# A change to a kernel

A Trainium2 kernel in raw Bass. Each change is traced through the code before it is run; then its result is given, and at the end why.

## The inputs

The reference program's inputs, by name, type and shape:

~~~text
x: float32 [128, 32, 128]
ctx_1024: float32 [128, 257, 128]
mask_BxSxS2_ik1: int32 [128, 32, 257]
L0_xattn_Wq: float32 [128, 128]
L0_xattn_bq: float32 [128]
L0_xattn_Wk: float32 [128, 128]
L0_xattn_bk: float32 [128]
L0_xattn_Wv: float32 [128, 128]
L0_xattn_bv: float32 [128]
L0_xattn_Wo: float32 [128, 128]
L0_xattn_bo: float32 [128]
L0_attn_w_q: float32 [128, 128]
L0_attn_w_k: float32 [128, 32]
L0_attn_w_v: float32 [128, 32]
L0_attn_w_o: float32 [128, 128]
L0_ffn_Wg: float32 [128, 8]
L0_ffn_W1: float32 [8, 128, 256]
L0_ffn_W2: float32 [8, 256, 128]
~~~

## The kernel

This version passes the check below. Parts that the changes do not touch are left out, as marked.

~~~python
from contextlib import ExitStack
import numpy as np
import concourse.bass as bass
from concourse import mybir
F32 = mybir.dt.float32
I32 = mybir.dt.int32
F32R = mybir.dt.float32r
BF16 = mybir.dt.bfloat16
ALU = mybir.AluOpType
ACT = mybir.ActivationFunctionType
AX_X = mybir.AxisListType.X
P = 128
HD = 8
NG = 4
SQ = 32
BT = P // SQ
BIG = float(2.0 ** 100)
EPS = 1e-5
def shape_constants(B, S):
    c = np.arange(P)
    one = np.float32
    out = {}
# ... lines 23 to 38 left out
_CONSTS = ["ident", "headmask", "rope", "same_expert", "earlier_tile", "rank", "head16", "same_query"]
def perceiver_block(nc, x, ctx_in, mask, Wq, bq, Wk, bk, Wv, bv, Wo, bo,
                    w_q, w_k, w_v, w_o, Wg, W1, W2,
                    c_ident, c_head, c_rope, c_same, c_earlier, c_rank, c_head16, c_query, out):
    NB, S, D = x.shape
    S2 = ctx_in.shape[1]
    T = NB * S
    NT = T // P
    KC = (S2 - 1) // P
    E, F = Wg.shape[1], W1.shape[2]
    FC = F // P
    CAP = max(1, T // E)
    assert (D, S, NB % BT, S2 - KC * P, E) == (P, SQ, 0, 1, 8)
    SCALE = 1.0 / float(np.sqrt(np.float32(HD)))
    HALVES = NT // 16
    NP = NB // 2
    KEYS = KC * P
    with ExitStack() as ctx:
        def sb(name, shape, dt=F32):
            return ctx.enter_context(nc.sbuf_tensor(name, shape, dt))
        def sem(name):
            return ctx.enter_context(nc.semaphore(name))
        banks01 = [ctx.enter_context(nc.psum_tensor(f"bank{i}", [P, 512], F32)) for i in range(2)]
        EB = ctx.enter_context(nc.psum_tensor("energy", [P, NG, 512], F32))
        banks67 = [ctx.enter_context(nc.psum_tensor(f"bank{i}", [P, 512], F32)) for i in (6, 7)]
        psum = [banks01[0][:, :], banks01[1][:, :]] + [EB[:, k, :] for k in range(NG)] \
# ... lines 65 to 69 left out
        earlier = sb("earlier", [P, P])
# ... lines 71 to 77 left out
        SEL_Q = sb("SEL_Q", [P, P], BF16)
        bias = sb("bias", [P, 3])
        brow = sb("brow", [1, P])
        BROW = sb("BROW", [P, P])
# ... lines 82 to 89 left out
        X = sb("X", [P, NT, P])
        QT = sb("QT", [P, T])
        OT = sb("OT", [P, T])
# ... lines 93 to 97 left out
        STAT = sb("STAT", [P, NT, BT, 2, NG])
        ML = sb("ML", [P, NT], I32)
        MLB = sb("MLB", [P, NT])
        VL = sb("VL", [P, P])
# ... lines 102 to 104 left out
        KB = sb("KB", [P, 4, BT, NG, SQ])
        VB = sb("VB", [P, 4, BT, NG, HD])
# ... lines 107 to 110 left out
        def sbc(name, shape, dt=F32):
            return cross.enter_context(nc.sbuf_tensor(name, shape, dt))
        KLT = sbc("KLT", [P, NB])
        KLB = sbc("KLB", [P, NB, 16])
        DIFF = sbc("DIFF", [P, 2, 4, NT, NG])
        MIN = sbc("MIN", [P, 4, NT, NG])
        TOTAL = sbc("TOTAL", [P, 4, NT, NG])
        COEF = sbc("COEF", [P, 2, NT, 4 * NG])
        VLT = sbc("VLT", [P, NT, P])
        OC = sbc("OC", [P, 2, BT * P])
        CX = sbc("CX", [P, 4, 2, KEYS // 32, 32])
        MK = sbc("MK", [P, 4, 2, KEYS], I32)
        MZ = sbc("MZ", [P, 4, 2, KEYS], BF16)
        CT = sbc("CT", [P, 2, 2 * KEYS])
        KS = sbc("KS", [P, 2, 2 * KEYS])
        VT = sbc("VT", [P, 4, 2 * KEYS])
        QB = sbc("QB", [P, 2, BT, 4, SQ])
        PR = sbc("PR", [P, BT, NG, KEYS])
        PT = sbc("PT", [P, 2, 2, NG, KEYS])
# ... lines 130 to 132 left out
        XH = sb("XH", [P, T], F32R)
        XL = sb("XL", [P, T], F32R)
        QKR = sb("QKR", [P, 4, 2, P])
        QD = sb("QD", [P, 4, BT, 4, SQ])
        SP = sb("SP", [P, 4, BT, P])
        TQ = sb("TQ", [P, 4, 4, P])
        SX = sb("SX", [P, 4, 16, SQ])
# ... lines 140 to 142 left out
        SO = sb("SO", [P, 4, P])
        w1_s = sb("w1_s", [P, E, F])
        w2_s = sb("w2_s", [P, E, FC, P])
        SPREAD = TQ
        RTO = xg
        OTP = SX
        ELAST = DIFF[:, 1, :, :, :]
        CLAST = xt[:, 0, :]
        CLT = xt[:, 1, :]
        v_last = nc.dram_tensor("v_last", (NB, P), F32, kind="Internal").ap()
        assert NB == P
        PRB = sb("PRB", [P, NT, E])
        rmx = sb("rmx", [P, NT])
        PRT = sb("PRT", [P, HALVES, P])
# ... lines 157 to 163 left out
        SEL = sb("SEL", [P, NT, E])
        KEY = sb("KEY", [P, NT, E])
        RT = sb("RT", [P, NT, E])
        any_ = sb("any_", [P, NT])
        GATE = sb("GATE", [P, NT, E])
        HT = [[TQ[:, FC * k + j, :, :].rearrange("p w c -> p (w c)") for j in range(FC)] for k in range(2)]
        LATE = 3
        KEPT = [[OT[:, e * 512:(e + 1) * 512] for e in range(E)],
                [(KB if e < 4 else QD)[:, e % 4, :, :, :].rearrange("p b h q -> p (b h q)") for e in range(E)],
                [(SX if e < 4 else SP)[:, e % 4, :, :].rearrange("p b k -> p (b k)") for e in range(E)]]
        NLX = 4
# ... lines 175 to 200 left out
        ev_w = sem("ev_w")
        ev_t = sem("ev_t")
        ev_o = sem("ev_o")
        pe_o = sem("pe_o")
        pool_c = sem("pool_c")
        pool_o = sem("pool_o")
        pool_q = sem("pool_q")
        pool_m = sem("pool_m")
        dve_min = sem("dve_min")
        act_exp = sem("act_exp")
# ... lines 211 to 298 left out
        def wait_reuse(eng, s, v):
            if not (isinstance(v, int) and v <= 0):
                eng.wait_ge(s, v)
        def pair(i, r):
            return 4 * i + r, r % 4, 2 * i + r // 2
        def step_range(eng, step):
            for p in range(8):
                step(p // 4, p % 4)
            with eng.Fori(2, NP // 4 - 1) as i:
                for r in range(4):
                    step(i, r)
            for p in range(NP - 4, NP):
                step(p // 4, p % 4)
        def pipeline(eng, stages, n, width, lags):
            def step(t, j):
                for lag, body in stages:
                    if not isinstance(t, int) or 0 <= t - lag < n:
                        body(t - lag, (j - lag) % width)
# ... lines 317 to 325 left out
        def mm(o, l, r, start=True, stop=True):
            return nc.tensor.matmul(o, l, r, start=start, stop=stop, skip_group_check=True)
        def tr(o, i, n=P):
            return nc.tensor.transpose(o, i, ident[0:n, 0:n])
# ... lines 330 to 333 left out
        N_Q = 16 * (len(small_q) + 3 + 1)
        N_X = 16 * len(small_x)
        N_S = 16 * (len(small_s) + 1 + NG)
        @block.sync
        def _(sp):
# ... lines 339 to 343 left out
            def load_pair(p, k, first):
# ... lines 345 to 354 left out
                for e in range(2):
                    sp.dma_start(MK[:, k, e, :], mask[bass.ds(2 * p + e, 1), :, 0:KEYS]
                                 .broadcast_to([4, SQ, KEYS])).then_inc(ld_mask[k], 16)
            for p in range(4):
                load_pair(p, p, True)
# ... lines 360 to 372 left out
            with sp.Fori(1, NP // 4) as i:
                for k in range(4):
                    load_pair(i * 4 + k, k, False)
            sp.wait_ge(ev_o, NP)
            sp.dma_start(w1_s[:, :, :], W1.rearrange("e c f -> c e f")).then_inc(ld_ffn, 16)
            sp.dma_start(w2_s[:, :, :, :], W2.rearrange("e (j f) c -> f e j c", f=P)).then_inc(ld_ffn, 16)
            def store(g):
                sp.dma_start(out_tiles[:, bass.ds(g * 4, 4), :], X[:, bass.ds(g * 4, 4), :]).then_inc(st_out, 16)
            for g in range(LATE):
                sp.wait_ge(f_late, (g + 1) * (4 * E))
# ... lines 383 to 388 left out
        def _(act):
# ... lines 390 to 396 left out
            GX = NT // NLX // 4
            def root(u, h):
                if u % GX == 0:
                    act.wait_ge(n0_std, u // GX + 1)
                    part = std[:, u * 4:(u + GX) * 4]
                    nc.scalar.activation(part, part, ACT.Sqrt).then_inc(n0_rstd, 1)
            def evac_x(u, h):
                act.wait_ge(n0_tr, u + 1)
                wait_reuse(act, n0_q, u - 1)
                nc.scalar.activation(xg[:, h, :], psum[h][:, :], ACT.Copy).then_inc(n0_xt, 1)
            def evac_q(u, h):
                act.wait_ge(n0_q, u + 1)
                nc.scalar.activation(QT[:, bass.ds(u * 512, 512)], psum[2 + h][:, :], ACT.Identity,
                                     bias=qbias[:, :], scale=-SCALE).then_inc(n0_qt, 1)
            for u in range(NT // 4 + 1):
# ... lines 412 to 418 left out
            def evac_k(i, r):
                p, k, t = pair(i, r)
                act.wait_ge(pe_k, p + 1)
                wait_reuse(act, pe_s, p - 1)
                nc.scalar.activation(KS[:, k % 2, :], psum[0][:, :], ACT.Identity, bias=bias[:, 1:2])\
                    .then_inc(ev_k, 1)
            def evac_values(i, r):
                p, k, t = pair(i, r)
                act.wait_ge(pe_v, p + 1)
                wait_reuse(act, pe_o, 2 * p - 6)
                nc.scalar.activation(VT[:, k, :], psum[6], ACT.Copy).then_inc(ev_w, 1)
            def exponents(i, r, g):
                p, k, t = pair(i, r)
                act.wait_ge(dve_min, 4 * p + (g + 1))
                for e in range(2):
                    b = 2 * (k % 2) + e
                    nc.scalar.activation(PR[:, b, g, :], EB[:, g, e * KEYS:(e + 1) * KEYS], ACT.Exp,
                                         bias=STAT[:, bass.ds(t, 1), b, 1, g:g + 1].rearrange("p a g -> p (a g)"),
                                         scale=-1.0,
                                         accum_out=STAT[:, bass.ds(t, 1), b, 0, g:g + 1]
                                         .rearrange("p a g -> p (a g)")).then_inc(act_exp, 1)
            def evac_out(i, r):
                q, k, t = pair(i, r)
                act.wait_ge(pe_o, 2 * q + 2)
                if not (isinstance(q, int) and q < 4):
                    act.wait_ge(pool_o, t - 1)
                half = slice((k % 2) * 2 * P, (k % 2) * 2 * P + 2 * P)
                nc.scalar.activation(OC[:, (k // 2) % 2, half], psum[6][:, half], ACT.Copy).then_inc(ev_o, 1)
            def step(i, r):
                p, k, t = pair(i, r)
                start = isinstance(p, int)
                if not (start and not 1 <= p < NP - 1):
                    evac_k(i, r + 1)
                if not (start and p < 1):
                    evac_values(i, r)
                exponents(i, r, 0)
                exponents(i, r, 1)
                if not (start and p < 2):
                    evac_out(i, r - 2)
                exponents(i, r, 2)
                exponents(i, r, 3)
            nc.scalar.activation(warm[:, :], warm[:, :], ACT.Exp)
            evac_k(0, 0)
            evac_values(0, 0)
            evac_k(0, 1)
            act.wait_ge(vl_ok, 1)
            act.dma_start(v_last, VL[:, :]).then_inc(st_vl, 16)
            step_range(act, step)
            evac_out(NP // 4, -2)
            act.wait_ge(m_diff, 4)
            nc.scalar.activation(DIFF[:, :, :, :, :], DIFF[:, :, :, :, :], ACT.Exp).then_inc(m_exp, 1)
            evac_out(NP // 4, -1)
            def spread(u, j):
                if u % 2 == 0:
                    act.wait_ge(m_coef, u + 1)
                wait_reuse(act, pe_ra, u - 1)
                nc.scalar.activation(SPREAD[:, j, :, :].rearrange("p i (h d) -> p (i h) d", d=HD),
                                     COEF[:, 0, 4 * u:4 * u + 4, :].rearrange("p i (h a) -> p (i h) a", a=1)
                                     .broadcast_to([P, 64, HD]), ACT.Copy).then_inc(act_spread, 1)
            def evac_inverse(u, j):
                act.wait_ge(pe_ra, u + 1)
                wait_reuse(act, pool_t1, u - 1)
                nc.scalar.activation(RTO[:, j, :], psum[6 + j][:, :], ACT.Copy).then_inc(act_r, 1)
            for u in range(NT // 4 + 1):
                if u < NT // 4:
# ... lines 484 to 486 left out
            act.wait_ge(ld_ffn, 32)
            nc.scalar.activation(W1H[:, :, :], w1_s[:, :, :], ACT.Copy).then_inc(w1_h, 1)
            act.wait_ge(n1_std, 1)
            nc.scalar.activation(std[:, :], std[:, :], ACT.Sqrt).then_inc(n1_rstd, 1)
            nc.scalar.activation(warm[:, :], warm[:, :], ACT.Exp)
            def centre(t, j):
                wait_reuse(act, a_tr, t - 3)
                nc.scalar.activation(xn[:, 0, j, :], X[:, bass.ds(t, 1), :].rearrange("p a c -> p (a c)"), ACT.Identity,
                                     bias=shift[:, bass.ds(t, 1)], scale=rstd[:, bass.ds(t, 1)]).then_inc(a_xn, 1)
            def evac_xt(t, j):
                act.wait_ge(a_tr, t + 1)
                wait_reuse(act, a_v, t - 3)
                nc.scalar.activation(xt[:, j, :], psum[0][:, 0:P], ACT.Copy).then_inc(a_xt, 1)
            def exp_scores(t, j):
                act.wait_ge(a_sx, t + 1)
                nc.scalar.activation(SX[:, j, :, :], SX[:, j, :, :], ACT.Exp, scale=SCALE).then_inc(a_ex, 1)
            def evac_probs(t, j):
                act.wait_ge(a_pt, t + 1)
                wait_reuse(act, a_o, t - 3)
                nc.scalar.activation(SP[:, j, :, :].rearrange("p b k -> p (b k)"), psum[6][:, :],
                                     ACT.Copy).then_inc(a_sp, 1)
            def evac_o(t, j):
                act.wait_ge(a_o, t + 1)
                wait_reuse(act, a_wo, t - 3)
                nc.scalar.activation(SO[:, j, :], psum[7][:, 0:P], ACT.Copy).then_inc(a_so, 1)
            def own_values(t, j):
                act.wait_ge(a_v, t + 1)
                wait_reuse(act, a_o, t - 3)
                for g in range(NG):
                    rows = slice(g * 32, g * 32 + 32)
                    last = nc.scalar.activation(VB[rows, j, :, g, :],
                                                psum[1][rows, 0:P].rearrange("p (b k d) -> p b k d", b=BT, k=NG)
                                                [:, :, g, :], ACT.Copy)
                last.then_inc(a_vb, 1)
            def own_keys(t, j):
                act.wait_ge(a_qk, t + 1)
                wait_reuse(act, a_s, t - 3)
                for g in range(NG):
                    rows = slice(g * 32, g * 32 + 32)
                    last = nc.scalar.activation(KB[rows, j, :, g, :],
                                                QKR[rows, j, 1, :].rearrange("p (b k) -> p b k", b=BT), ACT.Copy)
                last.then_inc(a_kb, 1)
# ... lines 529 to 535 left out
            def evac_router(u, h):
                act.wait_ge(r_tr, u + 1)
                wait_reuse(act, r_lg, u - 1)
                wait_reuse(act, r_xl, u - 1)
                nc.scalar.activation(xg[:, h, :], psum[h][:, :], ACT.Copy).then_inc(r_xt, 1)
                nc.scalar.activation(XH[:, bass.ds(u * 512, 512)], psum[h][:, :], ACT.Copy).then_inc(r_xh, 1)
            pipeline(act, [(0, evac_router)], NT // 4, 2, 2)
            act.wait_ge(t_act, 1)
            nc.scalar.activation(PRB[:, :, :], PRB[:, :, :], ACT.Exp).then_inc(t_exp, 1)
            nc.scalar.activation(warm[:, :], warm[:, :], ACT.Gelu)
            def gelu(i, e):
                u = i * E + e
                for j in range(FC):
                    act.wait_ge(f_h, u * FC + (j + 1))
                    if j == 0 and not (isinstance(u, int) and u < 2):
                        act.wait_ge(f_y, u - 1)
                    nc.scalar.activation(HT[e % 2][j], psum[2 * (e % 2) + j][:, :], ACT.Gelu)\
                        .then_inc(f_g, 1)
            def keep(i, e):
                act.wait_ge(f_y, i * E + e + 1)
                nc.scalar.activation(KEPT[i][e], psum[4 + e % 2][:, :], ACT.Copy).then_inc(f_keep, 1)
            for u in range(LATE * E):
                gelu(u // E, u % E)
# ... lines 559 to 565 left out
        def _(pool):
# ... lines 567 to 574 left out
            def queries_by_head(t, k, first):
                if not first:
                    pool.wait_ge(pe_s, 2 * t - 2)
                nc.gpsimd.tensor_tensor(
                    QB[:, k, :, :, :],
                    QT[:, bass.ds(t * P, P)].rearrange("p (b a q) -> p b a q", b=BT, a=1).broadcast_to([P, BT, 4, SQ]),
                    headmask[:, :].rearrange("p (a h c) -> p a h c", a=1, c=1).broadcast_to([P, BT, 4, SQ]),
                    ALU.mult).then_inc(pool_q, 1)
            def masked_keys(k):
                nc.gpsimd.tensor_scalar(MZ[:, k, :, :], MK[:, k, :, :], 0.0, None, ALU.is_equal).then_inc(pool_m, 1)
            def keep_own(t, k):
                pool.wait_ge(ev_o, 2 * t + 2)
                own = OC[:, k, :].rearrange("p (b h q) -> p b h q", b=BT, h=4)
                nc.gpsimd.tensor_tensor(
                    own, own, headmask[:, :].rearrange("p (a h c) -> p a h c", a=1, c=1).broadcast_to([P, BT, 4, SQ]),
                    ALU.mult).then_inc(pool_c, 1)
                pool.wait_ge(pool_c, 2 * t + 1)
                nc.gpsimd.tensor_tensor(own[:, :, 0:2], own[:, :, 0:2], own[:, :, 2:4], ALU.add).then_inc(pool_c, 1)
                pool.wait_ge(pool_c, 2 * t + 2)
                nc.gpsimd.tensor_tensor(OT[:, bass.ds(t * P, P)].rearrange("p (b q) -> p b q", b=BT),
                                        own[:, :, 0], own[:, :, 1], ALU.add).then_inc(pool_o, 1)
            def tile(i, h, first):
                t = 2 * i + h
                for e in range(2):
                    pool.wait_ge(ld_mask[2 * h + e], 32 * i + 32)
                queries_by_head(t, h, first)
                for e in range(2):
                    masked_keys(2 * h + e)
                if not (isinstance(t, int) and t < 3):
                    keep_own(t - 3, (h + 1) % 2)
# ... lines 605 to 624 left out
            def coefficients(c):
                cs = slice(8 * c, 8 * c + 8)
                pool.wait_ge(m_inv, c + 1)
                for w in range(2):
                    nc.gpsimd.tensor_tensor(COEF[:, w, cs, :].rearrange("p i (g k) -> p k i g", g=NG),
                                            DIFF[:, w, :, cs, :], TOTAL[:, :, cs, :], ALU.mult).then_inc(m_coef, 1)
            def last_values(u, j):
                if u % 2 == 0:
                    pool.wait_ge(m_coef, u + 2)
                wait_reuse(pool, pe_rb, u - 1)
                nc.gpsimd.tensor_tensor(SPREAD[:, 2 + j, :, :].rearrange("p i (h d) -> p (i h) d", d=HD),
                                        VLT[:, 4 * u:4 * u + 4, :].rearrange("p i (h d) -> p (i h) d", d=HD),
                                        COEF[:, 1, 4 * u:4 * u + 4, :].rearrange("p i (h a) -> p (i h) a", a=1)
                                        .broadcast_to([P, 64, HD]), ALU.mult).then_inc(pool_clv, 1)
            def weigh_out(u, j):
                pool.wait_ge(act_r, u + 1)
                wait_reuse(pool, dve_otn, u - 1)
                nc.gpsimd.tensor_tensor(OTP[:, j, :, :].rearrange("p n k -> p (n k)"), OT[:, u * 512:(u + 1) * 512],
                                        RTO[:, j, :], ALU.mult).then_inc(pool_t1, 1)
            pool.wait_ge(pool_o, NT)
            pool.wait_ge(ld_vl, 16 * BT)
            for u in range(NT // 4 + 1):
# ... lines 647 to 654 left out
            def rotate(t, j):
                pool.wait_ge(a_tq, 2 * t + 2)
                wait_reuse(pool, a_s, t - 3)
                nc.gpsimd.tensor_tensor(QKR[:, j, :, :], TQ[:, j, 0::2, :], TQ[:, j, 1::2, :], ALU.add)\
                    .then_inc(a_qk, 1)
            def spread_queries(t, j):
                pool.wait_ge(a_qk, t + 1)
                nc.gpsimd.tensor_tensor(
                    QD[:, j, :, :, :],
                    QKR[:, j, 0, :].rearrange("p (b a q) -> p b a q", b=BT, a=1).broadcast_to([P, BT, 4, SQ]),
                    headmask[:, :].rearrange("p (a h c) -> p a h c", a=1, c=1).broadcast_to([P, BT, 4, SQ]),
                    ALU.mult).then_inc(a_qd, 1)
            def normalise_probs(t, j):
                pool.wait_ge(a_inv, t + 1)
                nc.gpsimd.tensor_tensor(
                    SX[:, j, :, :], SX[:, j, :, :],
                    sinv[:, j, :].rearrange("p (n a) -> p n a", a=1).broadcast_to([P, 16, SQ]),
                    ALU.mult).then_inc(a_pn, 1)
            pipeline(pool, [(2, rotate), (4, normalise_probs), (2, spread_queries)], NT, 4, 6)
            def input_rest(u, h):
                pool.wait_ge(r_xh, u + 1)
                nc.gpsimd.tensor_tensor(XL[:, bass.ds(u * 512, 512)], xg[:, h, :],
                                        XH[:, bass.ds(u * 512, 512)], ALU.subtract).then_inc(r_xl, 1)
            pipeline(pool, [(0, input_rest)], NT // 4, 2, 2)
        @block.tensor
        def _(pe):
# ... lines 681 to 687 left out
            def turn_norm(u, h):
                wait_reuse(pe, n0_xt, u - 1)
                for j in range(4):
                    pe.wait_ge(n0_xn, 4 * u + (j + 1))
                    last = tr(psum[h][:, j * P:(j + 1) * P], xn[:, h, j, :])
                last.then_inc(n0_tr, 1)
            def queries(u, h):
                pe.wait_ge(n0_xt, u + 1)
                wait_reuse(pe, n0_qt, u - 1)
                mm(psum[2 + h][:, :], wq_s[:, :], xg[:, h, :]).then_inc(n0_q, 1)
            pipeline(pe, [(0, turn_norm), (1, queries)], NT // 4, 2, 2)
            def keys(i, r):
                p, k, t = pair(i, r)
                pe.wait_ge(ev_l, p + 1)
                wait_reuse(pe, ev_k, p)
                mm(psum[0], wk_s[:, :], CT[:, k % 2, :]).then_inc(pe_k, 1)
            def values(i, r):
                p, k, t = pair(i, r)
                pe.wait_ge(ev_l, p + 1)
                wait_reuse(pe, ev_o, p - 2)
                for c in range(2 * KC):
                    last = mm(psum[6][:, c * P:(c + 1) * P], CT[:, k % 2, c * P:(c + 1) * P], wv_s[:, :])
                last.then_inc(pe_v, 1)
            def energies(i, r):
                p, k, t = pair(i, r)
                pe.wait_ge(pool_m, p + 1)
                wait_reuse(pe, act_exp, 8 * p)
                for g in range(NG):
                    rows = slice(32 * g, 32 * g + 32)
                    mm(EB[:, g, :], SEL_Q[rows, :], MZ[rows, k, :, :].rearrange("p e k -> p (e k)"), stop=False)
                pe.wait_ge(ev_k, p + 1)
                if k % 2 == 0:
                    pe.wait_ge(pool_q, t + 1)
                for e in range(2):
                    for g in range(NG):
                        rows = slice(32 * g, 32 * g + 32)
                        cols = slice(e * KEYS, (e + 1) * KEYS)
                        last = mm(EB[:, g, cols],
                                  QB[rows, (k // 2) % 2, 2 * (k % 2) + e, :, :].rearrange("p h q -> p (h q)"),
                                  KS[rows, k % 2, cols], start=False)
                last.then_inc(pe_s, 1)
            def turn(i, r, c):
                p, k, t = pair(i, r)
                half, e = c % 2, c // 2
                b = 2 * (k % 2) + e
                pe.wait_ge(act_exp, 8 * p + (4 * half + e + 3))
                wait_reuse(pe, ev_t, 4 * p + (e + 1 if half else e - 1))
                for w in range(2):
                    for j in range(KC):
                        col = (w * KC + j) * P
                        last = tr(psum[1 if e else 7][:, col:col + P], PR[:, b, 2 * half + w, j * P:(j + 1) * P])
                last.then_inc(pe_t, 1)
            def attend(i, r):
                p, k, t = pair(i, r)
                pe.wait_ge(ev_t, 4 * p + 4)
                pe.wait_ge(ev_w, min(p + 3, NP) if isinstance(p, int) else p + 3)
                wait_reuse(pe, ev_o, p)
                for e in range(2):
                    b = 2 * (k % 2) + e
                    for j in range(KC):
                        for g in range(NG):
                            c = (e * KC + j) * P + 32 * g
                            last = mm(psum[6][32 * g:32 * g + 32, b * P:(b + 1) * P], VT[:, k, c:c + 32],
                                      PT[:, k % 2, e, g, j * P:(j + 1) * P], start=(j == 0), stop=(j == KC - 1))
                    last.then_inc(pe_o, 1)
            def last_energies():
                pe.wait_ge(klb_ok, 1)
                pe.wait_ge(ev_k, NP)
                for t in range(NT):
                    for b in range(BT):
                        n = t * BT + b
                        last = mm(psum[0][32 * b:32 * b + 32, 16 * t:16 * t + 16], QT[:, n * SQ:(n + 1) * SQ],
                                  KLB[:, n, :])
                last.then_inc(pe_el, 1)
            def step(i, r):
                p, k, t = pair(i, r)
                start = isinstance(p, int)
                if not (start and p >= NP):
                    energies(i, r)
                if not (start and not 1 <= p <= NP):
                    turn(i, r - 1, 1)
                    turn(i, r - 1, 3)
                if not (start and p < 2):
                    attend(i, r - 2)
                if not (start and p + 2 >= NP):
                    keys(i, r + 2)
                if not (start and p >= NP):
                    turn(i, r, 0)
                if not (start and p + 1 >= NP):
                    values(i, r + 1)
                if not (start and p >= NP):
                    turn(i, r, 2)
            pe.wait_ge(n0_qt, NT // 4)
            pe.wait_ge(brow_sp, 1)
            pe.wait_ge(sel_ok, 1)
            pe.wait_ge(ld_wx, N_X)
            pe.wait_ge(dve_clt, 1)
            mm(psum[4][:, 0:P], CLT, wv_s[:, :]).then_inc(pe_vl, 1)
            mm(psum[5][:, 0:P], wk_s[:, :], CLT).then_inc(pe_kl, 1)
            keys(0, 0)
            values(0, 0)
            keys(0, 1)
            pe.wait_ge(vl_ok, 1)
            pe.wait_ge(klt_ok, 1)
            step_range(pe, step)
            last_energies()
            step(NP // 4, 0)
            pe.wait_ge(act_exp, 4 * NB)
            for k in range(4):
                for b in range(BT):
                    last = mm(psum[2 + k][32 * b:32 * b + 32, 0:NT * 2 * NG],
                              ident[32 * k:32 * k + 32, 32 * k:32 * k + 32],
                              STAT[32 * k:32 * k + 32, :, b, :, :].rearrange("p i s g -> p i (s g)"))
            last.then_inc(pe_stat, 1)
            step(NP // 4, 1)
            def turn_inverse(u, j):
                pe.wait_ge(act_spread, u + 1)
                if u < 2:
                    pe.wait_ge(ev_o, NP)
                wait_reuse(pe, act_r, u - 1)
                for i in range(4):
                    last = tr(psum[6 + j][:, i * P:(i + 1) * P], SPREAD[:, j, i, :])
                last.then_inc(pe_ra, 1)
            def turn_last(u, j):
                pe.wait_ge(pool_clv, u + 1)
                if u < 2:
                    pe.wait_ge(ev_t, 4 * NP)
                wait_reuse(pe, dve_otn, u - 1)
                for i in range(4):
                    last = tr(psum[j][:, i * P:(i + 1) * P], SPREAD[:, 2 + j, i, :])
                last.then_inc(pe_rb, 1)
            def out_project(u, j):
                pe.wait_ge(dve_otn, u + 1)
                wait_reuse(pe, dve_x1, u - 1)
                for i in range(4):
                    last = mm(psum[2 + j][:, i * P:(i + 1) * P],
                              OTP[:, 2 + j, :, :].rearrange("p n k -> p (n k)")[:, i * P:(i + 1) * P], wo_s[:, :])
                last.then_inc(pe_x1, 1)
# ... lines 826 to 834 left out
            def turn_x(t, j):
                pe.wait_ge(a_xn, t + 1)
                wait_reuse(pe, a_xt, t)
                tr(psum[0][:, 0:P], xn[:, 0, j, :]).then_inc(a_tr, 1)
            def project(t, j):
                pe.wait_ge(a_xt, t + 1)
                wait_reuse(pe, a_tq, 2 * t - 2)
                for w in range(4):
                    last = mm(psum[2 + j % 2][:, w * P:(w + 1) * P], wqk[:, w, :], xt[:, j, :])
                last.then_inc(a_p, 1)
            def self_values(t, j):
                wait_reuse(pe, a_vb, t)
                for b in range(BT):
                    for g in range(4):
                        last = mm(psum[1][32 * g:32 * g + 32, 32 * b:32 * b + 32],
                                  xt[:, j, b * SQ:(b + 1) * SQ], sw_v[:, :])
                last.then_inc(a_v, 1)
            def scores(t, j):
                pe.wait_ge(a_kb, t + 1)
                pe.wait_ge(a_qd, t + 1)
                wait_reuse(pe, a_sx, t - 1)
                for b in range(BT):
                    last = mm(psum[4 + j % 2][:, b * P:(b + 1) * P],
                              QD[:, j, b, :, :].rearrange("p h q -> p (h q)"),
                              KB[:, j, b, :, :].rearrange("p h q -> p (h q)"))
                last.then_inc(a_s, 1)
            def turn_probs(t, j):
                pe.wait_ge(a_pn, t + 1)
                wait_reuse(pe, a_sp, t)
                for b in range(BT):
                    last = tr(psum[6][:, b * P:(b + 1) * P],
                              SX[:, j, 4 * b:4 * b + 4, :].rearrange("p n k -> p (n k)"))
                last.then_inc(a_pt, 1)
            def weigh_values(t, j):
                pe.wait_ge(a_sp, t + 1)
                pe.wait_ge(a_vb, t + 1)
                wait_reuse(pe, a_x2, t)
                for b in range(BT):
                    for g in range(4):
                        last = mm(psum[7][32 * g:32 * g + 32, b * SQ:(b + 1) * SQ],
                                  VB[:, j, b, :, :].rearrange("p h d -> p (h d)"),
                                  SP[:, j, b, g * SQ:(g + 1) * SQ])
                last.then_inc(a_o, 1)
            def project_out(t, j):
                pe.wait_ge(a_so, t + 1)
                mm(psum[7][:, P:2 * P], SO[:, j, :], sw_o[:, :]).then_inc(a_wo, 1)
# ... lines 881 to 883 left out
            def turn_router(u, h):
                wait_reuse(pe, r_xh, u - 1)
                for j in range(4):
                    pe.wait_ge(r_xn, 4 * u + (j + 1))
                    last = tr(psum[h][:, j * P:(j + 1) * P], xn[:, h, j, :])
                last.then_inc(r_tr, 1)
            def logits(u, h):
                pe.wait_ge(r_xt, u + 1)
                wait_reuse(pe, r_cp, u - 1)
                for j in range(4):
                    last = mm(psum[2 + h][:, j * E:(j + 1) * E], xg[:, h, j * P:(j + 1) * P], wg_s[:, :])
                last.then_inc(r_lg, 1)
# ... lines 896 to 900 left out
            def hidden(i, e):
                u = i * E + e
                for j in range(FC):
                    if not (isinstance(u, int) and u < 2):
                        pe.wait_ge(f_g, (u - 2) * FC + (j + 1))
                    for k, (w_part, x_part) in enumerate(((W1H, XL), (W1L, XH), (W1H, XH))):
                        last = mm(psum[2 * (e % 2) + j][:, :], w_part[:, e, j * P:(j + 1) * P],
                                  x_part[:, bass.ds(i * 512, 512)], start=(k == 0), stop=(k == 2))
                    last.then_inc(f_h, 1)
# ... lines 910 to 954 left out
            def group(i, more):
                hidden(i, 0)
                for e in range(E):
                    if e + 1 < E:
                        hidden(i, e + 1)
                    if more and e < more:
                        router_step(steps - more + e)
                    expand(i, e)
# ... lines 963 to 966 left out
        def _(dve):
            V = nc.vector
            chain = [0]
            def link(ins):
                chain[0] += 1
                ins.then_inc(dve_c, 1)
                dve.wait_ge(dve_c, chain[0])
            def moments_to_rstd(st_sem, rs_sem, count=1, tiles=slice(0, NT), done=None):
                me, mo = stats[:, tiles, 1], stats[:, tiles, 4]
                V.tensor_tensor(mv[:, tiles, 0], me, mo, ALU.add).then_inc(dve_c, 1)
# ... lines 977 to 987 left out
                link(V.reciprocal(rstd[:, tiles], std[:, tiles]))
                if done is not None:
                    V.scalar_tensor_tensor(shift[:, tiles], mv[:, tiles, 0], -1.0, rstd[:, tiles], ALU.mult, ALU.mult)\
                        .then_inc(done, 1)
            def normalise(dst, src, tile):
                return V.tensor_scalar(dst, src,
                                       mv[:, bass.ds(tile, 1), 0], rstd[:, bass.ds(tile, 1)],
                                       ALU.subtract, ALU.mult)
            link(V.memset(thr[:, :], 1 << bits[0]))
            TX = NT // NLX
            def norm_queries(u, h):
                wait_reuse(dve, n0_tr, u - 1)
                for j in range(4):
                    t = u * 4 + j
                    normalise(xn[:, h, j, :], X[:, t, :], t).then_inc(n0_xn, 1)
            for q in range(NLX):
                dve.wait_ge(ld_x[q], 16)
                with dve.Fori(q * TX // 4, (q + 1) * TX // 4) as i:
                    for j in range(4):
                        V.bn_stats(stats[:, bass.ds(i * 4 + j, 1), :].rearrange("p a s -> p (a s)"),
                                   X[:, bass.ds(i * 4 + j, 1), :].rearrange("p a c -> p (a c)"))\
                            .then_inc(dve_st1, 1)
                dve.wait_ge(dve_st1, (q + 1) * TX)
                moments_to_rstd(n0_std, n0_rstd, q + 1, slice(q * TX, (q + 1) * TX))
                if q == 1:
                    dve.wait_ge(brow_all, 1)
# ... lines 1014 to 1027 left out
                for w, s in ((0, a), (1, 1 - a)):
                    V.tensor_copy(wqk[:, w, :].rearrange("p (h a f) -> p h a f", h=NG * 4, a=2)[:, :, a, :],
                                  qv[:, :, s, :])
                    last = V.tensor_copy(
                        wqk[:, 2 + w, :].rearrange("p (k g a f) -> p k g a f", k=NG, g=4, a=2)[:, :, :, a, :],
                        kv[:, :, :, s, :].broadcast_to([P, NG, 4, 4]))
            last.then_inc(wqk_ok, 1)
            def key_minimum(i, r, g):
                p, k, t = pair(i, r)
                b = 2 * (k % 2)
                if g == 0:
                    dve.wait_ge(pe_s, p + 1)
                V.tensor_reduce(STAT[:, bass.ds(t, 1), b:b + 2, 1, g:g + 1].rearrange("p a b g -> p (a b g)"),
                                EB[:, g, :].rearrange("p (e k) -> p e k", e=2), AX_X, ALU.min).then_inc(dve_min, 1)
            def evac_turned(i, r, c):
                p, k, t = pair(i, r)
                half, e = c % 2, c // 2
                dve.wait_ge(pe_t, 4 * p + (3 + e if half else 1 + e))
                if not half:
                    wait_reuse(dve, pe_o, 2 * p - 2)
                V.tensor_copy(PT[:, k % 2, e, 2 * half:2 * half + 2, :].rearrange("p g k -> p (g k)"),
                              psum[1 if e else 7]).then_inc(ev_t, 1)
            def turn_context(i, r):
                p, k, t = pair(i, r)
                dve.wait_ge(ld_ctx[k], 128 * (i + r // 4) + 128)
                wait_reuse(dve, pe_v, p - 1)
                V.transpose(CT[:, k % 2, :], CX[:, k, :, :, :].rearrange("p e n i -> p (e n i)")).then_inc(ev_l, 1)
            def step(i, r):
                p, k, t = pair(i, r)
                start = isinstance(p, int)
                last = start and p >= NP
                later = not (start and p < 1)
                if not last:
                    key_minimum(i, r, 0)
                    key_minimum(i, r, 1)
                if later:
                    evac_turned(i, r - 1, 1)
                if not last:
                    key_minimum(i, r, 2)
                    key_minimum(i, r, 3)
                if later:
                    evac_turned(i, r - 1, 3)
                if not last:
                    evac_turned(i, r, 0)
                if not (start and p + 3 >= NP):
                    turn_context(i, r + 3)
                if not last:
                    evac_turned(i, r, 2)
            turn_context(0, 0)
            dve.wait_ge(pe_vl, 1)
            V.tensor_copy(VL[:, :], psum[4][:, 0:P]).then_inc(vl_ok, 1)
            dve.wait_ge(pe_kl, 1)
            V.tensor_scalar(KLT[:, :], psum[5][:, 0:P], bias[:, 1:2], None, ALU.add).then_inc(klt_ok, 1)
            turn_context(0, 1)
            turn_context(0, 2)
            step_range(dve, step)
            step(NP // 4, 0)
            dve.wait_ge(pe_el, 1)
            dve.wait_ge(mlb_ok, 1)
            stat = EB[:, :, 0:NT * 2 * NG].rearrange("p k (i s g) -> p k i s g", i=NT, s=2)
            for k in range(4):
                V.tensor_tensor(ELAST[:, k, :, :],
                                psum[0].rearrange("p (i g k) -> p k i g", i=NT, g=NG)[:, k],
                                MLB[:, :].rearrange("p (i a) -> p i a", a=1).broadcast_to([P, NT, NG]),
                                ALU.add).then_inc(dve_c, 1)
            chain[0] += 4
            dve.wait_ge(dve_c, chain[0])
            dve.wait_ge(pe_stat, 1)
            for k in range(4):
                V.tensor_tensor(MIN[:, k, :, :], stat[:, k, :, 1, :], ELAST[:, k, :, :], ALU.min).then_inc(dve_c, 1)
            chain[0] += 4
            dve.wait_ge(dve_c, chain[0])
            V.tensor_tensor(ELAST, MIN[:, :, :, :], ELAST, ALU.subtract)
            for k in range(4):
                last = V.tensor_tensor(DIFF[:, 0, k, :, :], MIN[:, k, :, :], stat[:, k, :, 1, :], ALU.subtract)
                last.then_inc(m_diff, 1)
            dve.wait_ge(m_exp, 1)
            for k in range(4):
                V.tensor_tensor(TOTAL[:, k, :, :], DIFF[:, 0, k, :, :], stat[:, k, :, 0, :], ALU.mult)\
                    .then_inc(dve_c, 1)
            chain[0] += 4
            dve.wait_ge(dve_c, chain[0])
            link(V.tensor_tensor(TOTAL[:, :, :, :], TOTAL[:, :, :, :], DIFF[:, 1, :, :, :], ALU.add))
            def invert(c):
                part = TOTAL[:, :, 8 * c:8 * c + 8, :]
                V.reciprocal(part, part).then_inc(m_inv, 1)
            dve.wait_ge(x_biased, 1)
            def add_last(u, j):
                dve.wait_ge(pool_t1, u + 1)
                dve.wait_ge(pe_rb, u + 1)
                wait_reuse(dve, pe_x1, u - 1)
                V.tensor_tensor(OTP[:, 2 + j, :, :].rearrange("p n k -> p (n k)"),
                                OTP[:, j, :, :].rearrange("p n k -> p (n k)"), psum[j], ALU.add).then_inc(dve_otn, 1)
            def cross_residual(u, j):
                dve.wait_ge(pe_x1, u + 1)
                xi = X[:, 4 * u:4 * u + 4, :].rearrange("p i c -> p (i c)")
                V.tensor_tensor(xi, xi, psum[2 + j], ALU.add).then_inc(dve_x1, 1)
            def cross_statistics(u):
                dve.wait_ge(dve_x1, u + 1)
                for t in range(4 * u, 4 * u + 4):
                    V.bn_stats(stats[:, t, :], X[:, t, :]).then_inc(dve_st1, 1)
# ... lines 1129 to 1140 left out
            def rotary(t, j):
                dve.wait_ge(a_p, t + 1)
                wait_reuse(dve, a_qk, t - 3)
                for w in range(2):
                    V.tensor_tensor(
                        TQ[:, j, w::2, :].rearrange("p w (b s) -> p w b s", b=BT),
                        psum[2 + j % 2][:, :].rearrange("p (w b s) -> p w b s", w=4, b=BT)[:, w::2],
                        rope[:, w, :].rearrange("p (c d s) -> p c d s", c=1, d=1)
                        .broadcast_to([P, 2, BT, SQ]), ALU.mult).then_inc(a_tq, 1)
            def shift_scores(t, j):
                dve.wait_ge(a_s, t + 1)
                V.tensor_reduce(smx[:, j, :], psum[4 + j % 2][:, :].rearrange("p (n k) -> p n k", n=16), AX_X,
                                ALU.max).then_inc(a_mx, 1)
                wait_reuse(dve, a_pt, t - 3)
                dve.wait_ge(a_mx, t + 1)
                V.tensor_tensor(SX[:, j, :, :], psum[4 + j % 2][:, :].rearrange("p (n k) -> p n k", n=16),
                                smx[:, j, :].rearrange("p (n a) -> p n a", a=1).broadcast_to([P, 16, SQ]),
                                ALU.subtract).then_inc(a_sx, 1)
            def sum_probs(t, j):
                dve.wait_ge(a_ex, t + 1)
                V.tensor_reduce(ssum[:, j, :], SX[:, j, :, :], AX_X, ALU.add).then_inc(a_sum, 1)
            def invert_sums(t, j):
                dve.wait_ge(a_sum, t + 1)
                V.reciprocal(sinv[:, j, :], ssum[:, j, :]).then_inc(a_inv, 1)
            def residual(t, j):
                dve.wait_ge(a_wo, t + 1)
                xi = X[:, bass.ds(t, 1), :].rearrange("p a c -> p (a c)")
                V.tensor_tensor(xi, xi, psum[7][:, P:2 * P], ALU.add).then_inc(a_x2, 1)
            def statistics(t, j):
                dve.wait_ge(a_x2, t + 1)
                V.bn_stats(stats[:, bass.ds(t, 1), :].rearrange("p a s -> p (a s)"),
                           X[:, bass.ds(t, 1), :].rearrange("p a c -> p (a c)")).then_inc(a_st, 1)
            pipeline(dve, [(4, sum_probs), (4, invert_sums), (6, residual), (3, shift_scores), (6, statistics),
                           (1, rotary)], NT, 4, 6)
            dve.wait_ge(a_st, NT)
            moments_to_rstd(n2_std, n2_rstd)
            def norm_router(u, h):
                wait_reuse(dve, r_tr, u - 1)
                for j in range(4):
                    t = u * 4 + j
                    normalise(xn[:, h, j, :], X[:, bass.ds(t, 1), :].rearrange("p a c -> p (a c)"), t)\
                        .then_inc(r_xn, 1)
            def keep_logits(u, h):
                dve.wait_ge(r_lg, u + 1)
                V.tensor_copy(PRB[:, bass.ds(u * 4, 4), :].rearrange("p i e -> p (i e)"),
                              psum[2 + h][:, 0:4 * E]).then_inc(r_cp, 1)
            pipeline(dve, [(0, norm_router), (2, keep_logits)], NT // 4, 2, 2)
            dve.wait_ge(r_cp, NT // 4)
            def over_experts(v):
                return v.rearrange("p (i a) -> p i a", a=1).broadcast_to([P, NT, E])
# ... lines 1191 to 1198 left out
            def bit_next(bit):
                return (1 << bit) >> 1
# ... lines 1201 to 1249 left out
            def add(i, e, outputs, done):
                for t in range(4):
                    xi = X[:, bass.ds(i * 4 + t, 1), :].rearrange("p a c -> p (a c)")
                    V.scalar_tensor_tensor(xi, outputs[:, t * P:(t + 1) * P],
                                           GATE[:, bass.ds(i * 4 + t, 1), e], xi, ALU.mult, ALU.add)\
                        .then_inc(done, 1)
            def add_next(i, e):
                u = i * E + e
                dve.wait_ge(f_y, u + 1)
                if e:
                    dve.wait_ge(f_x, 4 * (u - LATE * E))
                add(i, e, psum[4 + e % 2], f_x)
# ... lines 1262 to 1271 left out
_INS = ["x", "ctx_1024", "mask_BxSxS2_ik1", "L0_xattn_Wq", "L0_xattn_bq", "L0_xattn_Wk", "L0_xattn_bk",
        "L0_xattn_Wv", "L0_xattn_bv", "L0_xattn_Wo", "L0_xattn_bo", "L0_attn_w_q", "L0_attn_w_k",
        "L0_attn_w_v", "L0_attn_w_o", "L0_ffn_Wg", "L0_ffn_W1", "L0_ffn_W2"]
def kernel(**inputs):
# ... lines 1276 to 1279 left out
    for name in _INS:
        a = np.ascontiguousarray(inputs[name])
        arrays["in_" + name] = a
        args.append(nc.dram_tensor("in_" + name, a.shape, mybir.dt.from_np(a.dtype), kind="ExternalInput").ap())
    B, S, D = inputs["x"].shape
    table = shape_constants(B, S)
    for name in _CONSTS:
        a = np.ascontiguousarray(table[name])
        arrays["const_" + name] = a
        args.append(nc.dram_tensor("const_" + name, a.shape, F32, kind="ExternalInput").ap())
    args.append(nc.dram_tensor("out", (B, S, D), F32, kind="ExternalOutput").ap())
# ... lines 1291 to 1294 left out
~~~

## The check

Each version is built for the chip and then run in the instruction-level simulator with its race detector on. The run must end, and the outputs must be finite and agree with the reference within bounds. A version can fail by a data race, a semaphore race, a deadlock, NaN or inf, wrong values, a read of memory that it has not written, or a refusal by the build. The simulator fills memory that was never written with NaN and refuses most reads of bytes that still belong to an earlier tile.

## Change 1, to the kernel above

~~~diff
--- before.py
+++ after.py
@@ -429,21 +429,15 @@
                 nc.scalar.activation(VT[:, k, :], psum[6], ACT.Copy).then_inc(ev_w, 1)
             def exponents(i, r, g):
                 p, k, t = pair(i, r)
-                act.wait_ge(dve_min, 4 * p + (g + 1))
                 for e in range(2):
                     b = 2 * (k % 2) + e
+                    if e == 0 or g == 0:
+                        act.wait_ge(dve_min, 5 * p + (g + 2 if g else e + 1))
                     nc.scalar.activation(PR[:, b, g, :], EB[:, g, e * KEYS:(e + 1) * KEYS], ACT.Exp,
                                          bias=STAT[:, bass.ds(t, 1), b, 1, g:g + 1].rearrange("p a g -> p (a g)"),
                                          scale=-1.0,
                                          accum_out=STAT[:, bass.ds(t, 1), b, 0, g:g + 1]
                                          .rearrange("p a g -> p (a g)")).then_inc(act_exp, 1)
-            def evac_out(i, r):
-                q, k, t = pair(i, r)
-                act.wait_ge(pe_o, 2 * q + 2)
-                if not (isinstance(q, int) and q < 4):
-                    act.wait_ge(pool_o, t - 1)
-                half = slice((k % 2) * 2 * P, (k % 2) * 2 * P + 2 * P)
-                nc.scalar.activation(OC[:, (k // 2) % 2, half], psum[6][:, half], ACT.Copy).then_inc(ev_o, 1)
             def step(i, r):
                 p, k, t = pair(i, r)
                 start = isinstance(p, int)
@@ -451,12 +445,8 @@
                     evac_k(i, r + 1)
                 if not (start and p < 1):
                     evac_values(i, r)
-                exponents(i, r, 0)
-                exponents(i, r, 1)
-                if not (start and p < 2):
-                    evac_out(i, r - 2)
-                exponents(i, r, 2)
-                exponents(i, r, 3)
+                for g in range(NG):
+                    exponents(i, r, g)
             nc.scalar.activation(warm[:, :], warm[:, :], ACT.Exp)
             evac_k(0, 0)
             evac_values(0, 0)
@@ -464,10 +454,8 @@
             act.wait_ge(vl_ok, 1)
             act.dma_start(v_last, VL[:, :]).then_inc(st_vl, 16)
             step_range(act, step)
-            evac_out(NP // 4, -2)
             act.wait_ge(m_diff, 4)
             nc.scalar.activation(DIFF[:, :, :, :, :], DIFF[:, :, :, :, :], ACT.Exp).then_inc(m_exp, 1)
-            evac_out(NP // 4, -1)
             def spread(u, j):
                 if u % 2 == 0:
                     act.wait_ge(m_coef, u + 1)
@@ -764,18 +752,17 @@
                 start = isinstance(p, int)
                 if not (start and p >= NP):
                     energies(i, r)
+                if not (start and p < 2):
+                    attend(i, r - 2)
                 if not (start and not 1 <= p <= NP):
                     turn(i, r - 1, 1)
                     turn(i, r - 1, 3)
-                if not (start and p < 2):
-                    attend(i, r - 2)
                 if not (start and p + 2 >= NP):
                     keys(i, r + 2)
-                if not (start and p >= NP):
-                    turn(i, r, 0)
                 if not (start and p + 1 >= NP):
                     values(i, r + 1)
                 if not (start and p >= NP):
+                    turn(i, r, 0)
                     turn(i, r, 2)
             pe.wait_ge(n0_qt, NT // 4)
             pe.wait_ge(brow_sp, 1)
@@ -1037,8 +1024,20 @@
                 b = 2 * (k % 2)
                 if g == 0:
                     dve.wait_ge(pe_s, p + 1)
-                V.tensor_reduce(STAT[:, bass.ds(t, 1), b:b + 2, 1, g:g + 1].rearrange("p a b g -> p (a b g)"),
-                                EB[:, g, :].rearrange("p (e k) -> p e k", e=2), AX_X, ALU.min).then_inc(dve_min, 1)
+                    for e in range(2):
+                        V.tensor_reduce(STAT[:, bass.ds(t, 1), b + e, 1, g:g + 1].rearrange("p a g -> p (a g)"),
+                                        EB[:, g, e * KEYS:(e + 1) * KEYS], AX_X, ALU.min).then_inc(dve_min, 1)
+                else:
+                    V.tensor_reduce(STAT[:, bass.ds(t, 1), b:b + 2, 1, g:g + 1].rearrange("p a b g -> p (a b g)"),
+                                    EB[:, g, :].rearrange("p (e k) -> p e k", e=2), AX_X, ALU.min)\
+                        .then_inc(dve_min, 1)
+            def evac_out(i, r):
+                q, k, t = pair(i, r)
+                dve.wait_ge(pe_o, 2 * q + 2)
+                if not (isinstance(q, int) and q < 4):
+                    dve.wait_ge(pool_o, t - 1)
+                half = slice((k % 2) * 2 * P, (k % 2) * 2 * P + 2 * P)
+                V.tensor_copy(OC[:, (k // 2) % 2, half], psum[6][:, half]).then_inc(ev_o, 1)
             def evac_turned(i, r, c):
                 p, k, t = pair(i, r)
                 half, e = c % 2, c // 2
@@ -1060,18 +1059,18 @@
                 if not last:
                     key_minimum(i, r, 0)
                     key_minimum(i, r, 1)
-                if later:
-                    evac_turned(i, r - 1, 1)
+                if not (start and p < 2):
+                    evac_out(i, r - 2)
                 if not last:
                     key_minimum(i, r, 2)
                     key_minimum(i, r, 3)
                 if later:
+                    evac_turned(i, r - 1, 1)
                     evac_turned(i, r - 1, 3)
-                if not last:
-                    evac_turned(i, r, 0)
                 if not (start and p + 3 >= NP):
                     turn_context(i, r + 3)
                 if not last:
+                    evac_turned(i, r, 0)
                     evac_turned(i, r, 2)
             turn_context(0, 0)
             dve.wait_ge(pe_vl, 1)
@@ -1101,6 +1100,7 @@
             for k in range(4):
                 last = V.tensor_tensor(DIFF[:, 0, k, :, :], MIN[:, k, :, :], stat[:, k, :, 1, :], ALU.subtract)
                 last.then_inc(m_diff, 1)
+            evac_out(NP // 4, -1)
             dve.wait_ge(m_exp, 1)
             for k in range(4):
                 V.tensor_tensor(TOTAL[:, k, :, :], DIFF[:, 0, k, :, :], stat[:, k, :, 0, :], ALU.mult)\
~~~

### Trace

1. Hunks in order.
- ACT `exponents`: thresholds on `dve_min` become `5 * p + ...`, with a second wait for g = 0, e = 1.
- ACT `evac_out` is removed, with its calls in `step` and its two tail calls; it used psum[6], OC, `pe_o`, `pool_o`, `ev_o`.
- PE `step`: `attend` moves ahead of the two late turns, and `values(i, r + 1)` moves ahead of `turn(i, r, 0)`. Banks 6, 7 and 1 are touched.
- DVE `key_minimum`: g = 0 is split into two reductions, each incrementing `dve_min`.
- DVE `evac_out` is new: a `tensor_copy` from psum[6] to OC.
- DVE `step`: `evac_out` goes between minima 1 and 2, and the turned evacuations move later.
- DVE tail: `evac_out(NP // 4, -1)` goes after `m_diff`.

2. Do the `dve_min` counts match? Each pair gives 2 + 1 + 1 + 1 = 5 increments. For p = 0 the waits are 1, 2 (g = 0), then 3, 4, 5. For p = 10 they are 51, 52, 53, 54, 55. For p = 63 the last is 320 = 5 * 64. The g ≥ 1 reduction covers both e, so one wait at e = 0 is enough. The split operands stay [P, 256] from PSUM to a [P, 1] fp32 column of STAT. The counts are exact.

3. Is every pair evacuated once? NB = 128, so NP = 64 and NT = 32. DVE steps 2..63 evacuate q = 0..61, `step(NP // 4, 0)` takes q = 62 (`pair(16, -2)`: k = 2, t = 31), and the tail takes q = 63. In the Fori, r - 2 = -1 gives k = 3, t = 2i - 1, as it should. `ev_o` reaches 64. VectorE may read PSUM and write SBUF, and the data is fp32. OC's reuse is still held by `dve.wait_ge(pool_o, t - 1)`, so the moved waits came along.

4. Does DVE blocking in `evac_out` close a cycle? At step s it waits for `pe_o` 2s - 2, that is `attend(s - 2)`. That needs `ev_t` 4s - 4 (DVE step s - 1), `ev_w` s + 1 (ACT `evac_values(s)`, issued before `exponents(s)`), and `ev_o` s - 2 (DVE step s - 1). `energies(s)` ahead of it needs `act_exp` 8s, fed by the minima of step s - 1. The pool side, `pool_o` t - 1 with t = (s - 2) // 2, needs `keep_own(t - 2)`, which waits for `ev_o` 2t - 2, already given. `load_pair` is partly left out; nothing printed closes a cycle there.

5. Do the moved turns and contexts agree? PE turn order stays (p-1,1), (p-1,3), (p,0), (p,2), and DVE evacuates in the same order, so the `pe_t` and `ev_t` thresholds keep their meaning. `turn_context(s + 3)` waits for `pe_v` s + 2, which is `values(s + 1)` in PE step s, now ahead of `turn(s, 0)`. That `values` waits for `ev_o` s - 1, given earlier in DVE step s. There is no cycle.

6. Tail: `step(NP // 4, 1)` on PE runs `attend(63)`, waiting for `ev_t` 256, `ev_w` 64, `ev_o` 63; all come before the DVE tail. DVE then waits for `pe_o` 128, while ACT waits only for `m_diff` 4, already incremented. The final pool calls are left out, but the old ACT call also followed `m_diff`. `keep_own(31)` therefore could not precede whatever DVE needed before `m_diff`.

7. Bank 6 has two readers, `evac_values` on ACT and `evac_out` on DVE, and two PE writers. What orders `values(n)` after `evac_values(n - 1)`? In `values` only `wait_reuse(pe, ev_o, p - 2)` concerns this bank, and it names the other reader. For s ≥ 2, `attend(s - 2)` earlier in the step waits for `ev_w` s + 1, which covers `evac_values(s)` before `values(s + 1)`. At s = 2 that is `ev_w` ≥ 3, ahead of `values(3)`. Steps 0 and 1 skip `attend`, so they need hand tracing.

8. PE step 0: `energies(0)`, `keys(2)`, `values(1)`, `turn(0, 0)`, `turn(0, 2)`. `keys(2)` waits for `ev_k` ≥ 2. ACT's prologue is `evac_k(0, 0)`, `evac_values(0, 0)`, `evac_k(0, 1)`, so the second `ev_k` follows the read of bank 6 on the strict-FIFO ScalarE queue, with results in that sequence. `values(1)` is covered through that chain.

9. PE step 1: `energies(1)` waits for `pool_m` 2, `act_exp` 8, `ev_k` 2. `turn(0, 1)` waits for `act_exp` 7 and `ev_t` 1; `turn(0, 3)` for `act_exp` 8 and `ev_t` 2. `keys(3)` waits for `ev_l` 4 and `ev_k` 3. Then `values(2)` waits for `ev_l` 3, and its `wait_reuse(pe, ev_o, 0)` is dropped since v <= 0.
ACT step 0 ends with `exponents(0, ..)` (`act_exp` 8). Step 1 is `evac_k(1, r+1)`, namely `evac_k(2)` giving `ev_k` 3, and only then `evac_values(1)` giving `ev_w` 2, then `exponents(1, ..)`. The third `ev_k` therefore precedes `evac_values(1)`; it says nothing about that read.

10. Could another path cover it? `ev_l` 4 is `turn_context(3)` in DVE step 0, waiting for `ld_ctx[3]` and `pe_v` 2; `pe_v` 2 is `values(1)`, which `evac_values(1)` itself follows. `ev_t` 2 is DVE's evacuation of `turn(0, 2)`. `pool_m` 2 comes from the masks. None depends on ACT's `evac_values(1)`.
In the old order `turn(1, 0)` stood before `values(2)` and waited for `act_exp` 11, an exponent issued after `evac_values(1)`. The move of `turn(i, r, 0)` below `values` removes exactly that link. `values(2)` then writes all 512 columns of psum[6] while ACT may still be copying psum[6] into `VT[:, 1, :]`, unordered on the same bytes. The Trainium skill's PSUM page names a TensorE write beside a ScalarE read of one bank and quadrant a collision.

11. Does the new DVE reader also race on bank 6? `attend(s - 2)` follows `ev_w` s + 1, `evac_out(s - 2)` follows that attend, and `values(s + 1)` waits for `ev_o` s - 1. This closes for every s ≥ 2.

12. Weighing: counts, tail and progress hold. The one gap is the write by `values(2)` against ACT's read for pair 1. With `keys(3)` released by the instruction just before `evac_values(1)`, the two also fall close in time. The order is missing in every schedule, so a race detector is expected to report it early in the cross attention; no deadlock precedes it. The forecast is a data race on psum[6].

Verdict before the run: it fails with a data race (chance of passing: 6 in 100).

### Result

The version failed with a data race.

~~~text
PsumBankConflict: PSUM bank conflict (core 0): Activation READ(energy) and the earlier DVE READ(energy) both use PSUM bank 2, partitions 0-31, and nothing orders them: the earlier instruction is DVE instruction #116 and engine Activation is only synchronized with DVE instructions through #115.
Prior Instruction I-6831 : DVE TensorReduce out=[dt.float32@STAT_set+12:[[1024, 128], [1, 1]]] in=[dt.float32@energy_set+256:[[2048, 128], [1, 256]]] op=AluOpType.min axis=AxisListType.X  update:S[dve_min]++1
Current Instruction I-467 : ACT Activation wait:S[dve_min]>=1 out=[dt.float32@PR_set:[[4096, 128], [1, 256]], dt.float32@STAT_set:[[1024, 128], [1, 1]]] in=[dt.float32@energy_set:[[2048, 128], [1, 256]], dt.float32@STAT_set+4:[[1024, 128], [1, 1]], -1, 0] func=ActivationFunctionType.Exp  update:S[act_exp]++1
~~~

## Trying a fix

The current line is ACT's exponent for p = 0, g = 0, e = 0: it reads `energy` columns 0-255 after `dve_min` >= 1. The prior line, DVE #116, is the e = 1 minimum at `energy+256`. Both halves lie in bank 2. The change split the g = 0 reduction and let ACT start on its first increment, 5p + 1, so only #115 is ordered. ACT must wait for both increments, 5p + 2, before its first read; the g >= 1 thresholds 5p + g + 2 already cover a whole bank. One wait at e = 0 supplies this and keeps the split. Bank 6 has the gap named in step 10: `values(2)` lacks a wait for `ev_w` 2. Waiting there for `ev_w` p mends it without moving `turn` back.

~~~diff
--- before.py
+++ after.py
@@ -432,6 +432,6 @@
                 for e in range(2):
                     b = 2 * (k % 2) + e
-                    if e == 0 or g == 0:
-                        act.wait_ge(dve_min, 5 * p + (g + 2 if g else e + 1))
+                    if e == 0:
+                        act.wait_ge(dve_min, 5 * p + (g + 2))
                     nc.scalar.activation(PR[:, b, g, :], EB[:, g, e * KEYS:(e + 1) * KEYS], ACT.Exp,
                                          bias=STAT[:, bass.ds(t, 1), b, 1, g:g + 1].rearrange("p a g -> p (a g)"),
@@ -694,4 +694,5 @@
                 pe.wait_ge(ev_l, p + 1)
                 wait_reuse(pe, ev_o, p - 2)
+                wait_reuse(pe, ev_w, p)
                 for c in range(2 * KC):
                     last = mm(psum[6][:, c * P:(c + 1) * P], CT[:, k % 2, c * P:(c + 1) * P], wv_s[:, :])
~~~

ACT now reads each energy bank only after every minimum of that bank, with thresholds 2, 3, 4, 5 per pair. `values(p)` follows `evac_values(p - 1)`, which needs only `values(p - 1)` and `attend(p - 5)`, so no cycle appears. From step 2 the new wait repeats what `attend` already waited for. The remaining risk is a left-out line that relied on ACT doing the bank 6 evacuation, likely near the tail; the printed banks and buffers recount as ordered. Chance of passing: 87 in 100.

The patched version passed the check.

The run confirms that both hunks together pass; neither was tested alone, and the patched version was not run on a chip. The patch cures the reported fault but gives up the early start of the e = 0 exponent, so the split g = 0 reduction now releases nothing sooner. In the forecast, "needs only" is false: on ACT's queue `evac_k(i, r + 1)` and the exponents of the step before also precede `evac_values`. The tail risk was a guess at left-out lines.

## Why change 1 failed

The deciding rule is in the Trainium skill's PSUM page: accesses of two engines must be ordered per bank and quadrant, and reads against reads count, also at disjoint columns.

Before the change one reduction covered both halves, and its single increment released ACT, through `4 * p + (g + 1)`, only after all DVE reads of that bank.

A chip could be harmed too where the two reads overlap in time: the page measured ScalarE reads against VectorE reads at disjoint columns of one bank, with a collision error and mostly wrong data. How this kernel behaves on a chip was not run.

The trace in hindsight. The right outcome was reached by a wrong cause. Step 2 recounted `dve_min` correctly but did not ask which bank the second reduction was still reading at count 1. Step 12 is false in "The one gap is the write by `values(2)`": the two halves of `EB[:, 0, :]`, read by ACT and DVE, are another gap, and it is the one reported.

The gap of steps 9 and 10 looks real in the printed lines. The patched version closes it with `wait_reuse(pe, ev_w, p)`. The failing run stopped elsewhere, so it does not show that race. Step 4 left `load_pair` open. The failing result does not settle it, but the patched version keeps the moved `evac_out` and the new step orders, and its run ended without a deadlock.

To carry over. When a consumer on another engine is released earlier, as by splitting a PSUM reduction, check that every remaining access of the first engine to that bank and quadrant, reads included, is ordered against the consumer's accesses there, as well as the semaphore counts and the columns read.
